# A change to a kernel

A Trainium2 kernel in Tile for eight cores. Each change is traced through the code before it is run; then its result is given, and at the end why.

## The inputs

From the reference program:

~~~python
kernel_name = 'mk_seq_postln_d1_jaxref_r8_99d7b2'
~~~

The reference program's inputs, by name, type and shape, before any split over the cores:

~~~text
L0_attn_x: bfloat16 [32, 256, 128]
L0_attn_qkv_w: bfloat16 [384, 128]
L0_attn_qkv_b: bfloat16 [384]
L0_attn_proj_w: bfloat16 [128, 128]
L0_attn_proj_b: bfloat16 [128]
L0_ffn_ln1_w: bfloat16 [128]
L0_ffn_c_attn_w: bfloat16 [128, 384]
L0_ffn_c_proj_w: bfloat16 [128, 128]
L0_ffn_ln2_w: bfloat16 [128]
L0_ffn_router_w: bfloat16 [128, 8]
L0_ffn_w1: bfloat16 [128, 2048]
L0_ffn_w2: bfloat16 [2048, 128]
~~~

## The kernel

This version passes the check below.

~~~python
import math
import numpy as np
import ml_dtypes
from concourse import mybir
import concourse.bass as bass
BF = mybir.dt.bfloat16
F16 = mybir.dt.float16
F32 = mybir.dt.float32
U32 = mybir.dt.uint32
ALU = mybir.AluOpType
ACTF = mybir.ActivationFunctionType
AX = mybir.AxisListType
NB = 4
SC = 1.0 / math.sqrt(8.0)
EPS = 1e-5
RL_MIN, RL_MAX = 1e-30, 1e30
def input_shard_spec():
    return {"L0_attn_x": (("core_a", "core_b", "hbm"), None, None)}
def _consts():
    bf = ml_dtypes.bfloat16
    c = {}
    pos = np.arange(256, dtype=np.float64)
    inv = 1.0 / 10000.0 ** (np.arange(0, 8, 2) / 8.0)
    ang = pos[:, None] * inv[None, :]
    cos = np.repeat(np.cos(ang), 2, axis=1)
    sin = np.repeat(np.sin(ang), 2, axis=1)
    sin[:, 0::2] *= -1.0
    cs = np.stack([cos, sin], 1).reshape(2, 128, 16).transpose(1, 0, 2).reshape(128, 32)
    r = np.arange(128)
    mk = np.zeros((128, 6), np.float32)
    for j in range(2):
        mk[:, j] = (r // 16) % 2 == j
    for j in range(4):
        mk[:, 2 + j] = (r // 8) % 4 == j
    hm = np.zeros((128, 8, 8), np.float32)
    for h in range(8):
        hm[h * 16 : h * 16 + 8, h, :] = 1.0
    iota = np.tile(np.arange(8, dtype=np.float32), (128, 1))
    c["cf"] = np.concatenate([cs, mk, hm.reshape(128, 64), iota], 1).astype(np.float32)
    tri = (r[None, :] >= r[:, None]).astype(np.float32)
    pool = np.zeros((128, 8), np.float32)
    pool[r, r % 8] = 1.0
    ones0 = np.zeros((128, 128), np.float32)
    ones0[0] = 1.0
    c["cb"] = np.concatenate([np.eye(128, dtype=np.float32), ones0], 1).astype(bf)
    c["cb2"] = np.concatenate([np.tile(tri, (1, 4)), pool], 1).astype(bf)
    il = np.zeros((128, 2, 2, 128), np.float16)
    for t in range(2):
        for s in range(2):
            for p in range(128):
                q = 2 * p + s - 128 * t
                if 0 <= q < 128:
                    il[q, t, s, p] = 1.0
    c["ch"] = np.concatenate([np.eye(128, dtype=np.float16), il.reshape(128, 512)], 1)
    return c
def kernel(tc, ins, outs):
    nc = tc.nc
    out = outs[0]
    ins = {k: v[tuple(slice(None) for _ in v.shape)] for k, v in ins.items()}
    x = ins["L0_attn_x"]
    cst = {k: nc.inline_tensor(v, name="c_" + k) for k, v in _consts().items()}
    V, S, G, T, SY = nc.vector, nc.scalar, nc.gpsimd, nc.tensor, nc.sync
    with (
        tc.sbuf_pool(name="const", bufs=1) as cp,
        tc.sbuf_pool(name="pers", bufs=1) as pp,
        tc.sbuf_pool(name="work", bufs=3) as wp,
        tc.sbuf_pool(name="ptile", bufs=7) as ptp,
        tc.sbuf_pool(name="hpool", bufs=6) as hp,
        tc.psum_pool(name="psS", bufs=2) as psS,
        tc.psum_pool(name="psA", bufs=1) as psA,
        tc.psum_pool(name="psM", bufs=2) as psM,
        tc.psum_pool(name="psZ", bufs=1) as psZ,
    ):
        def load(name, ap, shape, dt, eng=SY):
            t = cp.tile(shape, dt, name=name)
            eng.dma_start(out=t[:], in_=ap)
            return t
        xs = pp.tile([128, 8, 128], BF, name="xs")
        xr = x.rearrange("b (t p) c -> p b t c", p=128)
        xsv = xs[:].rearrange("p (b t) c -> p b t c", t=2)
        SY.dma_start(out=xsv[:, 0], in_=xr[:, 0])
        cb = load("cb", cst["cb"][:, :], [128, 256], BF, S)
        qkvw = cp.tile([128, 3, 128], BF, name="qkvw")
        SY.dma_start(out=qkvw[:], in_=ins["L0_attn_qkv_w"].rearrange("(k p) c -> p k c", p=128))
        brow = cp.tile([128, 384], BF, name="brow")
        prow = cp.tile([128, 128], BF, name="prow")
        G.memset(brow[:], 0.0)
        G.memset(prow[:], 0.0)
        S.dma_start(out=brow[0:1, :], in_=ins["L0_attn_qkv_b"].unsqueeze(0))
        cf = load("cf", cst["cf"][:, :], [128, 110], F32, S)
        ch = load("ch", cst["ch"][:, :], [128, 640], F16)
        cb2 = load("cb2", cst["cb2"][:, :], [128, 520], BF)
        SY.dma_start(out=xsv[:, 1:4], in_=xr[:, 1:4])
        ident, ones0 = cb[:, 0:128], cb[:, 128:256]
        ident16, ilv = ch[:, 0:128], ch[:, 128:640].rearrange("p (t s q) -> p t s q", t=2, s=2)
        csv, mk, hm, iota8 = cf[:, 0:32].rearrange("p (t k d) -> p t k d", t=2, k=2), cf[:, 32:38], cf[:, 38:102], cf[:, 102:110]
        tri, pool8 = cb2[:, 0:512], cb2[:, 512:520]
        pw = cp.tile([128, 128], BF, name="pw")
        SY.dma_start(out=pw[:], in_=ins["L0_attn_proj_w"][:, :])
        SY.dma_start(out=prow[0:1, :], in_=ins["L0_attn_proj_b"].unsqueeze(0))
        lnw = cp.tile([128, 2], BF, name="lnw")
        SY.dma_start(out=lnw[:, 0:1], in_=ins["L0_ffn_ln1_w"].unsqueeze(1))
        SY.dma_start(out=lnw[:, 1:2], in_=ins["L0_ffn_ln2_w"].unsqueeze(1))
        caw = cp.tile([128, 384], BF, name="caw")
        SY.dma_start(out=caw[:], in_=ins["L0_ffn_c_attn_w"][:, :])
        cpw = cp.tile([128, 128], BF, name="cpw")
        SY.dma_start(out=cpw[:], in_=ins["L0_ffn_c_proj_w"][:, :])
        rtw = cp.tile([128, 8], BF, name="rtw")
        SY.dma_start(out=rtw[:], in_=ins["L0_ffn_router_w"][:, :])
        w1 = cp.tile([128, 2048], BF, name="w1")
        SY.dma_start(out=w1[:], in_=ins["L0_ffn_w1"][:, :])
        w2 = cp.tile([128, 16, 128], BF, name="w2")
        SY.dma_start(out=w2[:], in_=ins["L0_ffn_w2"].rearrange("(k p) c -> p k c", p=128))
        lnwf = cp.tile([128, 2], F32, name="lnwf")
        mhalf = cp.tile([128, 2], F32, name="mhalf")
        econ = cp.tile([128, 2], F32, name="econ")
        caws = cp.tile([128, 384], F16, name="caws")
        w1s = cp.tile([128, 2048], F16, name="w1s")
        rtws = cp.tile([128, 8], F16, name="rtws")
        sh1 = cp.tile([128, 1], F32, name="sh1")
        sh2 = cp.tile([128, 1], F32, name="sh2")
        va = []
        for i in range(8):
            t = pp.tile([128, 2, 16, 9], F16, name=f"va{i}")
            va.append(t)
        rl_all = pp.tile([128, 8, 32], F32, name="rl_all")
        xT = pp.tile([128, 8, 128], BF, name="xT")
        wcat = cp.tile([128, 3, 128], BF, name="wcat")
        pwT = cp.tile([128, 128], F16, name="pwT")
        qka = [pp.tile([128, 2, 32, 16], F16, name=f"qka{i}") for i in range(2)]
        kwa = [pp.tile([128, 2, 16, 16], F16, name=f"kwa{i}") for i in range(2)]
        cna = [pp.tile([128, 2, 16, 16], F16, name=f"cna{i}") for i in range(2)]
        kq1 = [pp.tile([128, 2, 4, 256], F16, name=f"kq1{i}") for i in range(3)]
        kq2 = [pp.tile([128, 4, 256], F16, name=f"kq2{i}") for i in range(4)]
        qms = [pp.tile([128, 2, 2, 256], F16, name=f"qm{i}") for i in range(3)]
        qm2s = [pp.tile([128, 4, 256], F16, name=f"qm2{i}") for i in range(3)]
        x1s = [pp.tile([128, 2, 128], F16, name=f"x1{i}") for i in range(4)]
        xn1T = [pp.tile([128, 2, 128], F16, name=f"xn1T{i}") for i in range(4)]
        xn2T = [pp.tile([128, 2, 128], F16, name=f"xn2T{i}") for i in range(4)]
        z2s = [pp.tile([128, 2, 128], F16, name=f"z2{i}") for i in range(4)]
        gates = [pp.tile([128, 8, 2], F32, name=f"gt{i}") for i in range(4)]
        fins = [pp.tile([128, 258 if i == 2 else 256], BF, name=f"fin{i}") for i in range(4)]
        everys = [pp.tile([128, 8, 258 if i == 2 else 256], BF, name=f"every{i}") for i in range(4)]
        avs, zps = {}, {}
        sh0 = cp.tile([128, 1], F32, name="sh0")
        cmask = cp.tile([128, 128], F32, name="cmask")
        sel = cp.tile([128, 16, 128], BF, name="sel")
        onec = cp.tile([128, 1], BF, name="onec")
        def qka_init(i, eng):
            eng.memset(qka[i][:], 0.0)
            eng.memset(qka[i][:, :, 16:32, 8:9], 1.0)
        def rstd(dst, var, n):
            e = wp.tile([128, n], F32, name="rse")
            G.tensor_scalar(out=e[:], in0=var, scalar1=EPS, scalar2=1.0, op0=ALU.add, op1=ALU.mult)
            G.tensor_tensor(out=dst, in0=e[:], in1=mhalf[:, 0:n], op=ALU.pow)
        def prep_late():
            G.tensor_copy(out=lnwf[:], in_=lnw[:])
            pt = psM.tile([128, 128], BF, name="m")
            T.transpose(pt[:], pw[:], ident)
            V.tensor_copy(out=pwT[:], in_=pt[:])
            yield
            G.tensor_scalar(out=caws[:], in0=caw[:], scalar1=lnwf[:, 0:1], scalar2=1.0, op0=ALU.mult, op1=ALU.mult)
            yield
        def prep_moe():
            G.tensor_scalar(out=rtws[:], in0=rtw[:], scalar1=lnwf[:, 1:2], scalar2=1.0, op0=ALU.mult, op1=ALU.mult)
            for k in range(8):
                G.tensor_scalar(out=w1s[:, 256 * k : 256 * k + 256], in0=w1[:, 256 * k : 256 * k + 256],
                                scalar1=lnwf[:, 1:2], scalar2=1.0, op0=ALU.mult, op1=ALU.mult)
                yield
        def zero(eng, *aps):
            for ap in aps:
                eng.memset(ap, 0.0)
                yield
        def stageA1(b, exact=False):
            qk, kw, cn, kq, vb = qka[b % 2], kwa[b % 2], cna[b % 2], kq1[b % 3], va[b]
            E = V if b == 0 else G
            copy = S.copy if b < 2 else V.tensor_copy
            pt = psM.tile([128, 2, 128], BF, name="m")
            for t in range(2):
                T.transpose(pt[:, t, :], xs[:, 2 * b + t, :], ident)
            V.tensor_copy(out=xT[:, 2 * b : 2 * b + 2, :], in_=pt[:])
            if b == 0:
                pt = psM.tile([128, 3, 128], BF, name="m")
                for k in range(3):
                    T.transpose(pt[:, k, :], qkvw[:, k, :], ident)
                V.tensor_copy(out=wcat[:, 0:2], in_=pt[:, 0:2])
                S.copy(out=wcat[:, 2], in_=pt[:, 2])
            yield
            for t in range(2):
                ps = psM.tile([128, 384], F32, name="m")
                T.matmul(ps[:], lhsT=xT[:, 2 * b + t, :], rhs=wcat[:].rearrange("p k c -> p (k c)"), start=True, stop=False)
                T.matmul(ps[:], lhsT=ones0, rhs=brow[:], start=False, stop=True)
                t1 = wp.tile([128, 32, 8], F32, name="t1")
                t2 = wp.tile([128, 32, 8], F32, name="t2")
                pv = ps[:, 0:256].rearrange("p (h d) -> p h d", d=8)
                V.tensor_tensor(out=t1[:], in0=pv, in1=csv[:, t, 0, :].unsqueeze(1).to_broadcast([128, 32, 8]), op=ALU.mult)
                for o in range(2):
                    V.tensor_tensor(out=t2[:, :, o:8:2], in0=pv[:, :, 1 - o : 8 : 2],
                                    in1=csv[:, t, 1, o:8:2].unsqueeze(1).to_broadcast([128, 32, 4]), op=ALU.mult)
                copy(out=vb[:, t, :, 0:8], in_=ps[:, 256:384].rearrange("p (h d) -> p h d", d=8))
                E.tensor_tensor(out=qk[:, t, :, 0:8], in0=t1[:], in1=t2[:], op=ALU.add)
                if b > 0:
                    yield
            kk = qk[:, :, 16:32, 0:8]
            sq = wp.tile([128, 2, 16, 8], F32, name="sq")
            E.tensor_tensor(out=sq[:], in0=kk, in1=kk, op=ALU.mult)
            if b > 0:
                yield
            if b > 1:
                yield
            ps = psM.tile([128, 4, 256], F16, name="m")
            for t in range(2):
                for k in range(4):
                    T.transpose(
                        ps[:, k, 128 * t : 128 * t + 128],
                        qk[:, t, 8 * k : 8 * k + 8, :].rearrange("p h e -> p (h e)"), ident16)
            qkT = wp.tile([128, 4, 256], F16, name="qkT")
            copy(out=qkT[:], in_=ps[:])
            if not exact:
                n1 = wp.tile([128, 32], F32, name="n1")
                n2 = wp.tile([128, 32], F32, name="n2")
                n3 = wp.tile([128, 32], F32, name="n3")
                if b > 1:
                    yield
                V.tensor_reduce(out=n1[:], in_=sq[:].rearrange("p t h d -> p (t h) d"), axis=AX.X, op=ALU.add)
                V.tensor_tensor(out=n2[:], in0=n1[:], in1=n1[:], op=ALU.mult)
                V.tensor_scalar(out=n3[:], in0=n2[:], scalar1=40000.0, scalar2=None, op0=ALU.add)
                V.reciprocal(out=n3[:], in_=n3[:])
                V.tensor_tensor(out=n2[:], in0=n2[:], in1=n3[:], op=ALU.mult)
                for t in range(2):
                    E.tensor_tensor(
                        out=kw[:, t, :, 0:8], in0=qk[:, t, 16:32, 0:8],
                        in1=n2[:, 16 * t : 16 * t + 16].unsqueeze(2).to_broadcast([128, 16, 8]), op=ALU.mult)
            if b > 1:
                yield
            for g in range(4):
                (S.copy if b == 0 else V.tensor_copy)(
                    out=kq[32 * g : 32 * g + 32, :, g, :], in_=qkT[32 * g : 32 * g + 32, 2:4, :])
            qc = qkT[:, 0:2, :]
            if not exact:
                yield
                if b > 0:
                    yield
                ps = psM.tile([128, 2, 8], F32, name="m")
                for u in range(2):
                    for t in range(2):
                        T.matmul(ps[:, u, :], lhsT=kw[:, t, 8 * u : 8 * u + 8, :].rearrange("p h e -> p (h e)"),
                                 rhs=pool8, start=(t == 0), stop=(t == 1))
                kg = wp.tile([128, 2, 8, 8], F16, name="kg")
                for u in range(2):
                    V.tensor_tensor(
                        out=kg[:, u, :, :], in0=ps[:, u, :].unsqueeze(1).to_broadcast([128, 8, 8]),
                        in1=hm.rearrange("p (h g) -> p h g", g=8), op=ALU.mult)
                yield
                ps = psM.tile([128, 2, 2, 64], F32, name="m")
                for t in range(2):
                    for u in range(2):
                        T.matmul(ps[:, t, u, :], lhsT=qkT[:, u, 128 * t : 128 * t + 128],
                                 rhs=kg[:, u, :, :].rearrange("p h g -> p (h g)"), start=True, stop=True)
                V.tensor_reduce(
                    out=cn[:, :, :, 8], in_=ps[:].rearrange("p t u (h g) -> p t (u h) g", g=8),
                    axis=AX.X, op=ALU.max, negate=True)
                yield
                ps = psM.tile([128, 2, 256], F16, name="m")
                for t in range(2):
                    for u in range(2):
                        T.transpose(ps[:, u, 128 * t : 128 * t + 128],
                                    cn[:, t, 8 * u : 8 * u + 8, :].rearrange("p h e -> p (h e)"), ident16)
                qct = wp.tile([128, 2, 256], F16, name="qc")
                V.tensor_tensor(out=qct[:], in0=ps[:], in1=qkT[:, 0:2, :], op=ALU.add)
                qc = qct[:]
            for j in range(2):
                V.tensor_scalar(out=qms[b % 3][:, :, j, :], in0=qc, scalar1=mk[:, j : j + 1], scalar2=None, op0=ALU.mult)
            yield
        def add_shift(dst, h, ex, q0, last):
            for k, part in enumerate(ex):
                rhs = part[:, q0:256]
                if len(dst.shape) == 3:
                    rhs = rhs.rearrange("p (t q) -> p t q", t=2)
                T.matmul(dst, lhsT=sel[:, h, :], rhs=rhs, start=False, stop=last and k == 1)
        def row_max(b, causal):
            nm = wp.tile([128, 2, 16], F32, name="nm", bufs=1)
            for t in range(2):
                for c in range(4):
                    ps = psS.tile([128, 4, 256], F32, name="s")
                    for e in range(4):
                        if causal:
                            T.matmul(ps[:, e, :], lhsT=qm2s[b % 3][:, e, 128 * t : 128 * t + 128], rhs=kq2[b][:, c, :],
                                     start=True, stop=True)
                        else:
                            u, g, j = c // 2, 2 * (c % 2) + e // 2, e % 2
                            T.matmul(ps[:, e, :], lhsT=qms[b % 3][:, u, j, 128 * t : 128 * t + 128],
                                     rhs=kq1[b % 3][:, u, g, :], start=True, stop=True)
                    src, n = ps, 256
                    if causal:
                        src, n = wp.tile([128, 4, 256], F32, name="cs4", bufs=1), 128 * (t + 1)
                        if t:
                            V.tensor_copy(out=src[:, :, 0:128], in_=ps[:, :, 0:128])
                        V.tensor_tensor(out=src[:, :, 128 * t : n], in0=ps[:, :, 128 * t : n],
                                        in1=cmask[:].unsqueeze(1).to_broadcast([128, 4, 128]), op=ALU.add)
                    V.tensor_reduce(out=nm[:, t, 4 * c : 4 * c + 4], in_=src[:, :, 0:n], axis=AX.X, op=ALU.max, negate=True)
            hi = wp.tile([128, 2, 128], BF, name="nmh", bufs=1)
            lo = wp.tile([128, 2, 128], BF, name="nml", bufs=1)
            G.memset(hi[:], 0.0)
            G.memset(lo[:], 0.0)
            V.tensor_copy(out=hi[:, :, 0:16], in_=nm[:])
            V.tensor_tensor(out=lo[:, :, 0:16], in0=nm[:], in1=hi[:, :, 0:16], op=ALU.subtract)
            parts = []
            for k, src in enumerate((hi, lo)):
                ps = psM.tile([128, 2, 128], BF, name="m")
                for t in range(2):
                    T.transpose(ps[:, t, :], src[:, t, :], ident)
                d = wp.tile([128, 256], BF, name=f"nmT{k}", bufs=1)
                V.tensor_copy(out=d[:], in_=ps[:].rearrange("p t q -> p (t q)"))
                parts.append(d)
            return parts
        def exact_pass():
            G.memset(sh0[:], 0.0)
            G.memset(cmask[:], 0.0)
            G.affine_select(out=cmask[:], in_=cmask[:], pattern=[[-1, 128]], compare_op=ALU.is_ge, fill=-1e30,
                            base=0, channel_multiplier=1)
            for h in range(16):
                V.tensor_copy(out=sel[:, h, :], in_=ident[:, h : h + 1].to_broadcast([128, 128]))
            for b in range(NB):
                for _ in stageA1(b, exact=True):
                    pass
                ex = row_max(b, False)
                for i in range(8):
                    iterB1(b, i, ex)()
                for _ in stageC1(b):
                    pass
                ex = row_max(b, True)
                for i in range(8):
                    later, mask = iterB2(b, i, ex)
                    mask()
                    later()
                for _ in stageC2(b):
                    pass
                for q in range(4):
                    for f in iterD(b, q):
                        f()
                for _ in stageE(b):
                    pass
            for b in range(NB):
                store(b)
        def check_range():
            ok = wp.tile([128, 2], F32, name="ok", bufs=1)
            rl = rl_all[:].rearrange("p s h -> p (s h)")
            V.tensor_reduce(out=ok[:, 0:1], in_=rl, axis=AX.X, op=ALU.min)
            yield
            V.tensor_reduce(out=ok[:, 1:2], in_=rl, axis=AX.X, op=ALU.max)
            yield
            G.tensor_scalar(out=ok[:, 0:1], in0=ok[:, 0:1], scalar1=RL_MIN, scalar2=1.0, op0=ALU.is_gt, op1=ALU.mult)
            G.tensor_scalar(out=ok[:, 1:2], in0=ok[:, 1:2], scalar1=RL_MAX, scalar2=1.0, op0=ALU.is_lt, op1=ALU.mult)
            G.tensor_tensor(out=fins[2][:, 256:257], in0=ok[:, 0:1], in1=ok[:, 1:2], op=ALU.mult)
            G.tensor_copy(out=fins[2][:, 257:258], in_=fins[2][:, 256:257])
            yield
        def newav(b):
            avs[b] = psA.tile([128, 2, 16, 9], F32, name="av")
        def iterB1(b, i, ex=None):
            u, g = i // 4, i % 4
            s = psS.tile([128, 2, 512], F32, name="s")
            for kb in range(2):
                T.matmul(s[:, kb, :], lhsT=kq1[b % 3][:, u, g, 128 * kb : 128 * kb + 128],
                         rhs=qms[b % 3][:, u, :, :].rearrange("p j q -> p (j q)"), start=True, stop=ex is None)
                for j in range(2 if ex else 0):
                    add_shift(s[:, kb, 256 * j : 256 * j + 256], 8 * u + 2 * g + j, ex, 0, j == 1)
            p = ptp.tile([128, 2, 2, 256], BF, name="p")
            S.activation(out=p[:].rearrange("p k j q -> p (k j q)"), in_=s[:].rearrange("p k q -> p (k q)"),
                         func=ACTF.Exp, bias=sh0[:, 0:1] if ex else sh1[:, 0:1], scale=SC)
            def later():
                if i == 0:
                    newav(b)
                av = avs[b]
                for j in range(2):
                    h = 8 * u + 2 * g + j
                    for qb in range(2):
                        for kb in range(2):
                            T.matmul(av[:, qb, h, :], lhsT=p[:, kb, j, 128 * qb : 128 * qb + 128],
                                     rhs=va[b][:, kb, h, :], start=(kb == 0), stop=(kb == 1))
            return later
        def iterB2(b, i, ex=None):
            g, jp = i // 2, i % 2
            vv, kq = va[4 + b], kq2[b]
            s = psS.tile([128, 1024], F32, name="s")
            q2 = qm2s[b % 3][:, 2 * jp : 2 * jp + 2, :]
            T.matmul(s[:, 0:512].rearrange("p (t j q) -> p t j q", t=2, j=2), lhsT=kq[:, g, 0:128],
                     rhs=q2.rearrange("p j (t q) -> p t j q", t=2), start=True, stop=ex is None)
            for j in range(2 if ex else 0):
                add_shift(s[:, 0:512].rearrange("p (t j q) -> p t j q", t=2, j=2)[:, :, j, :], 4 * g + 2 * jp + j, ex, 0, j == 1)
            T.matmul(s[:, 512:768].rearrange("p (j q) -> p j q", j=2), lhsT=kq[:, g, 128:256],
                     rhs=q2[:, :, 128:256], start=True, stop=ex is None)
            for j in range(2 if ex else 0):
                add_shift(s[:, 512 + 128 * j : 640 + 128 * j], 4 * g + 2 * jp + j, ex, 128, j == 1)
            p = ptp.tile([128, 3, 2, 128], BF, name="p")
            S.activation(out=p[:].rearrange("p a j q -> p (a j q)"), in_=s[:, 0:768], func=ACTF.Exp, bias=sh0[:, 0:1] if ex else sh2[:, 0:1], scale=SC)
            def mask():
                if jp == 0:
                    V.tensor_tensor(
                        out=p[:, 0:3:2, :, :].rearrange("p a j q -> p a (j q)"),
                        in0=p[:, 0:3:2, :, :].rearrange("p a j q -> p a (j q)"),
                        in1=tri.rearrange("p (a f) -> p a f", a=2), op=ALU.mult)
                else:
                    G.affine_select(
                        out=p[:, 0, :, :], in_=p[:, 0, :, :], pattern=[[0, 2], [1, 128]],
                        compare_op=ALU.is_ge, fill=0.0, base=0, channel_multiplier=-1)
                    V.tensor_tensor(
                        out=p[:, 2, :, :].rearrange("p j q -> p (j q)"), in0=p[:, 2, :, :].rearrange("p j q -> p (j q)"),
                        in1=tri[:, 0:256], op=ALU.mult)
            def later():
                if i == 0:
                    newav(4 + b)
                av = avs[4 + b]
                for j in range(2):
                    h = 4 * g + 2 * jp + j
                    T.matmul(av[:, 0, h, :], lhsT=p[:, 0, j, :], rhs=vv[:, 0, h, :], start=True, stop=True)
                    T.matmul(av[:, 1, h, :], lhsT=p[:, 1, j, :], rhs=vv[:, 0, h, :], start=True, stop=False)
                    T.matmul(av[:, 1, h, :], lhsT=p[:, 2, j, :], rhs=vv[:, 1, h, :], start=False, stop=True)
            return later, mask
        def iterD(b, q):
            xf = xn2T[b][:].rearrange("p t q -> p (t q)")
            s = psS.tile([128, 4, 256], F32, name="s")
            for f in range(4):
                T.matmul(s[:, f, :], lhsT=w1s[:, 128 * (4 * q + f) : 128 * (4 * q + f) + 128], rhs=xf, start=True, stop=True)
            h = hp.tile([128, 4, 256], F16, name="h")
            S.activation(out=h[:].rearrange("p f q -> p (f q)"), in_=s[:].rearrange("p f q -> p (f q)"), func=ACTF.Gelu)
            pr = hp.tile([128, 2, 2, 128], F16, name="pr")
            def later():
                ps = psM.tile([128, 2, 2, 128], F32, name="m")
                for e in range(2):
                    for t in range(2):
                        for f in range(2):
                            T.matmul(ps[:, e, t, :], lhsT=h[:, 2 * e + f, t:256:2],
                                     rhs=w2[:, 4 * q + 2 * e + f, :], start=(f == 0), stop=(f == 1))
                V.tensor_tensor(out=pr[:], in0=ps[:],
                                in1=gates[b][:, 2 * q : 2 * q + 2, :].unsqueeze(3).to_broadcast([128, 2, 2, 128]), op=ALU.mult)
                if b < 3:
                    G.tensor_tensor(out=pr[:, 0], in0=pr[:, 0], in1=pr[:, 1], op=ALU.add)
            def last():
                if q == 0:
                    z = psZ.tile([128, 2, 128], F32, name="z") if b % 2 == 1 else psA.tile([128, 2, 128], F32, name="av")
                    zps[b] = z
                    for s2 in range(2):
                        for t in range(2):
                            T.matmul(z[:, s2, :], lhsT=ilv[:, t, s2, :], rhs=z2s[b][:, t, :], start=(t == 0 and s2 == 0), stop=False)
                z = zps[b]
                n = 1 if b < 3 else 2
                for e in range(n):
                    T.matmul(z[:].rearrange("p t c -> p (t c)"), lhsT=ident16, rhs=pr[:, e].rearrange("p t c -> p (t c)"),
                             start=False, stop=(q == 3 and e == n - 1))
            return later, last
        def attn_norm(av, slot, yT):
            rl = rl_all[:, slot, :].rearrange("p (t h) -> p t h", t=2)
            V.reciprocal(out=rl, in_=av[:, :, :, 8])
            y = wp.tile([128, 2, 128], F16, name="y")
            V.tensor_tensor(
                out=y[:].rearrange("p t (h d) -> p (t h) d", d=8),
                in0=av[:].rearrange("p t h d -> p (t h) d")[:, :, 0:8],
                in1=rl_all[:, slot, :].unsqueeze(2).to_broadcast([128, 32, 8]), op=ALU.mult)
            yield
            ps = psM.tile([128, 2, 128], F16, name="m")
            for t in range(2):
                T.transpose(ps[:, t, :], y[:, t, :], ident16)
            V.tensor_copy(out=yT[:], in_=ps[:])
            yield
        def stats(src):
            st = wp.tile([128, 2, 6], F32, name="st")
            mv = wp.tile([128, 2, 2], F32, name="mv")
            for t in range(2):
                V.bn_stats(out=st[:, t, :], in_=src[:, t, :])
            for t in range(2):
                V.bn_aggr(out=mv[:, t, :], in_=st[:, t, :])
            r = wp.tile([128, 2], F32, name="r")
            rstd(r[:], mv[:, :, 1], 2)
            return mv, r
        def norm(dst, src, mv, r):
            for t in range(2):
                V.tensor_scalar(out=dst[:, t, :], in0=src[:, t, :], scalar1=mv[:, t, 0:1], scalar2=r[:, t : t + 1],
                                op0=ALU.subtract, op1=ALU.mult)
        def stageC1(b):
            yT = wp.tile([128, 2, 128], F16, name="yT")
            yield from attn_norm(avs[b], 2 * b, yT)
            z = psZ.tile([128, 2, 128], F32, name="z")
            for t in range(2):
                T.matmul(z[:, t, :], lhsT=yT[:, t, :], rhs=pwT[:], start=True, stop=False)
                T.matmul(z[:, t, :], lhsT=ident, rhs=xs[:, 2 * b + t, :], start=False, stop=False)
                T.matmul(z[:, t, :], lhsT=ones0, rhs=prow[:], start=False, stop=True)
            mv, r = stats(z)
            yield
            v2 = wp.tile([128, 2], F32, name="v2")
            G.tensor_tensor(out=v2[:], in0=r[:], in1=r[:], op=ALU.mult)
            G.tensor_scalar(out=v2[:], in0=v2[:], scalar1=-EPS, scalar2=1.0 + EPS, op0=ALU.mult, op1=ALU.add)
            yield
            r2 = wp.tile([128, 2], F32, name="r2")
            G.tensor_tensor(out=r2[:], in0=v2[:], in1=mhalf[:], op=ALU.pow)
            yield
            x1 = x1s[b]
            norm(x1, z, mv, r)
            xn = wp.tile([128, 2, 128], F16, name="xn")
            yield
            yield
            for t in range(2):
                V.tensor_scalar(out=xn[:, t, :], in0=x1[:, t, :], scalar1=r2[:, t : t + 1], scalar2=None, op0=ALU.mult)
            yield
            ps = psM.tile([128, 2, 128], F16, name="m")
            for t in range(2):
                T.transpose(ps[:, t, :], xn[:, t, :], ident16)
            xt = xn1T[b]
            V.tensor_copy(out=xt[:], in_=ps[:])
            yield
            xf = xt[:].rearrange("p t q -> p (t q)")
            ps = psM.tile([128, 2, 256], F32, name="m")
            for k in range(2):
                T.matmul(ps[:, k, :], lhsT=caws[:, 128 * k : 128 * k + 128], rhs=xf, start=True, stop=True)
            qk2 = wp.tile([128, 2, 256], F16, name="qk2")
            V.tensor_copy(out=qk2[:], in_=ps[:])
            yield
            for g in range(4):
                V.tensor_copy(out=kq2[b][32 * g : 32 * g + 32, g, :], in_=qk2[32 * g : 32 * g + 32, 1, :])
            yield
            for j in range(4):
                V.tensor_scalar(out=qm2s[b % 3][:, j, :], in0=qk2[:, 0, :], scalar1=mk[:, 2 + j : 3 + j], scalar2=None, op0=ALU.mult)
            yield
            ps = psM.tile([128, 2, 128], F32, name="m")
            for t in range(2):
                T.matmul(ps[:, t, :], lhsT=xt[:, t, :], rhs=caws[:, 256:384], start=True, stop=True)
            V.tensor_copy(out=va[4 + b][:, :, :, 0:8], in_=ps[:].rearrange("p t (h d) -> p t h d", d=8))
            yield
        def stageC2(b):
            yT = wp.tile([128, 2, 128], F16, name="yT")
            yield from attn_norm(avs[4 + b], 2 * b + 1, yT)
            z = psZ.tile([128, 2, 128], F32, name="z")
            for t in range(2):
                T.matmul(z[:, t, :], lhsT=yT[:, t, :], rhs=cpw[:], start=True, stop=False)
                T.matmul(z[:, t, :], lhsT=ident16, rhs=x1s[b][:, t, :], start=False, stop=True)
            mv, r = stats(z)
            V.tensor_tensor(out=z2s[b][:], in0=z[:], in1=x1s[b][:], op=ALU.add)
            yield
            yield
            yield
            xn = wp.tile([128, 2, 128], F16, name="xn")
            norm(xn, z, mv, r)
            yield
            ps = psM.tile([128, 2, 128], F16, name="m")
            for t in range(2):
                T.transpose(ps[:, t, :], xn[:, t, :], ident16)
            xt = xn2T[b]
            V.tensor_copy(out=xt[:], in_=ps[:])
            yield
            ps = psM.tile([128, 2, 8], F32, name="m")
            for t in range(2):
                T.matmul(ps[:, t, :], lhsT=xt[:].rearrange("p t q -> p (t q)")[:, t:256:2], rhs=rtws[:], start=True, stop=True)
            lg = wp.tile([128, 2, 8], F32, name="lg")
            V.tensor_copy(out=lg[:], in_=ps[:])
            mx = wp.tile([128, 2, 8], F32, name="mx")
            ix = wp.tile([128, 2, 8], U32, name="ix")
            for t in range(2):
                V.max(out=mx[:, t, :], in_=lg[:, t, :])
            d = wp.tile([128, 2], F32, name="gd")
            V.tensor_tensor(out=d[:], in0=mx[:, :, 1], in1=mx[:, :, 0], op=ALU.subtract)
            e2 = wp.tile([128, 2], F32, name="ge")
            G.tensor_tensor(out=e2[:], in0=econ[:], in1=d[:], op=ALU.pow)
            for t in range(2):
                V.max_index(out=ix[:, t, :], in_max=mx[:, t, :], in_values=lg[:, t, :])
            ixf = wp.tile([128, 2, 2], F32, name="ixf")
            V.tensor_copy(out=ixf[:], in_=ix[:, :, 0:2])
            yield
            if b < 3:
                yield
            g = wp.tile([128, 2, 2], F32, name="gg")
            g1 = wp.tile([128, 2], F32, name="g1")
            V.tensor_scalar(out=g1[:], in0=e2[:], scalar1=1.0, scalar2=None, op0=ALU.add)
            V.reciprocal(out=g[:, :, 0], in_=g1[:])
            V.tensor_tensor(out=g[:, :, 1], in0=e2[:], in1=g[:, :, 0], op=ALU.mult)
            gt = gates[b]
            gb = wp.tile([128, 8, 2], F32, name="gb")
            for t in range(2):
                G.tensor_scalar(out=gt[:, :, t], in0=iota8, scalar1=ixf[:, t, 0:1], scalar2=g[:, t, 0:1], op0=ALU.is_equal, op1=ALU.mult)
                G.tensor_scalar(out=gb[:, :, t], in0=iota8, scalar1=ixf[:, t, 1:2], scalar2=g[:, t, 1:2], op0=ALU.is_equal, op1=ALU.mult)
            G.tensor_tensor(out=gt[:], in0=gt[:], in1=gb[:], op=ALU.add)
            yield
        def stageE(b):
            mv, r = stats(zps[b])
            yield
            yield
            if b == 0:
                yield
            norm(fins[b][:, 0:256].rearrange("p (t c) -> p t c", t=2), zps[b], mv, r)
            yield
            send(b)
            yield
        def send(b):
            every, fin = everys[b], fins[b]
            with tc.collective(replica_groups=[list(range(8))], shared_outs=[every[:]], sems=1) as cc:
                (recv,) = cc.sems
                cc.remote_dma_broadcast_einops(
                    every[:], fin[:], remote_sem=recv, repeat="R p f -> S p R f")
                cc.wait_inc(recv, 16, acquire=[every[:]])
        def store(b):
            ov = out[:, :, :].rearrange("(r b) (p t) c -> b p r (t c)", b=NB, t=2)
            SY.dma_start(out=ov[b, :, 0:4], in_=everys[b][:, 0:4, 0:256])
            SY.dma_start(out=ov[b, :, 4:8], in_=everys[b][:, 4:8, 0:256])
        ET = mybir.EngineType
        with tc.manual_schedule(engines={ET.PE, ET.Activation, ET.DVE, ET.Pool}):
            qka_init(0, V)
            G.memset(kwa[0][:], 0.0)
            G.memset(cna[0][:], 0.0)
            V.memset(kq1[0][:], 0.0)
            G.memset(sh1[:], -25.0)
            G.memset(sh2[:], -20.0)
            G.memset(mhalf[:], -0.5)
            G.memset(econ[:], math.e)
            G.memset(onec[:], 1.0)
            for i in range(4):
                G.memset(va[i][:, :, :, 8:9], 1.0)
            qka_init(1, G)
            G.memset(kwa[1][:], 0.0)
            G.memset(cna[1][:], 0.0)
            a0, a1 = stageA1(0), stageA1(1)
            next(a0)
            next(a0)
            G.memset(kq1[1][:], 0.0)
            for _ in a0:
                next(a1)
            stream = [("B1", b, i) for b in range(4) for i in range(8)]
            stream += [("B2", b, i) for b in range(4) for i in range(8)]
            stream += [("D", b, i) for b in range(4) for i in range(4)]
            starts = {}
            def begin(at, gen, then=0):
                starts.setdefault(at, []).append((gen, then))
            begin(0, a1)
            begin(0, zero(G, kq1[2][:]))
            begin(0, prep_late())
            begin(2, stageA1(2))
            begin(6, prep_moe())
            begin(11, stageA1(3))
            begin(14, zero(G, *(kq2[i][:] for i in range(4))))
            for b in range(4):
                begin(8 * b + 10 + (b > 2), stageC1(b), (19, 26, 32, 37)[b])
                begin(43 + 8 * b + (b < 3), stageC2(b))
                begin(64 + 4 * b + (8 if b < 3 else 7), stageE(b))
            for i in range(4, 8):
                G.memset(va[i][:, :, :, 8:9], 1.0)
            begin(72, check_range())
            due, active = {}, []
            it = 0
            while it < len(stream) or active or any(k >= it for k in due) or any(k >= it for k in starts):
                if it < len(stream):
                    kind, b, i = stream[it]
                    if kind == "D":
                        l1, l2 = iterD(b, i)
                        due.setdefault(it + 2, []).append(l1)
                        due.setdefault(it + (5 if it == 68 else 4 if it < 78 else 3), []).append(l2)
                    else:
                        if kind == "B1":
                            l, lag = iterB1(b, i), 2
                        else:
                            (l, m), lag = iterB2(b, i), 4
                            due.setdefault(it + 1, []).append(m)
                        due.setdefault(it + lag + (i == 0), []).append(l)
                for f in due.pop(it, []):
                    f()
                new = starts.pop(it, [])
                for a in new + [a for a in active if it >= a[1]]:
                    if next(a[0], "end") == "end":
                        if a in active:
                            active.remove(a)
                    elif a in new:
                        active.append(a)
                it += 1
            okr = wp.tile([128, 1], F32, name="okr", bufs=1)
            okb = wp.tile([128, 1], BF, name="okb", bufs=1)
            flag = wp.tile([1, 1], mybir.dt.int32, name="flag", bufs=1)
            V.tensor_reduce(out=okr[:], in_=everys[2][:, :, 256], axis=AX.X, op=ALU.min)
            V.tensor_copy(out=okb[:], in_=okr[:])
            ps = psM.tile([1, 1], F32, name="m")
            T.matmul(ps[:], lhsT=okb[:], rhs=onec[:], start=True, stop=True)
            V.tensor_scalar(out=flag[:], in0=ps[:], scalar1=127.5, scalar2=None, op0=ALU.is_lt)
        for b in range(NB):
            store(b)
        redo = nc.values_load(flag[0:1, 0:1], min_val=0, max_val=1)
        with tc.If(redo > 0, preferred_fallthrough_block=False):
            exact_pass()
~~~

## The check

Each version is built for the chip and then run in the instruction-level simulator with its race detector on. The run must end, and the outputs must be finite and agree with the reference within bounds. A version can fail by a data race, a semaphore race, a deadlock, NaN or inf, wrong values, a read of memory that it has not written, or a refusal by the build. The simulator fills memory that was never written with NaN and refuses most reads of bytes that still belong to an earlier tile. Tile gives a tile its slot at its first write; tiles of one tag take their slots in the order in which the code first writes them, while other ready work may be reordered; a deadlock over slots is found when the kernel is built.

## Change 1, to the kernel above

~~~diff
--- before.py
+++ after.py
@@ -434,8 +434,6 @@
                                      rhs=w2[:, 4 * q + 2 * e + f, :], start=(f == 0), stop=(f == 1))
                 V.tensor_tensor(out=pr[:], in0=ps[:],
                                 in1=gates[b][:, 2 * q : 2 * q + 2, :].unsqueeze(3).to_broadcast([128, 2, 2, 128]), op=ALU.mult)
-                if b < 3:
-                    G.tensor_tensor(out=pr[:, 0], in0=pr[:, 0], in1=pr[:, 1], op=ALU.add)
             def last():
                 if q == 0:
                     z = psZ.tile([128, 2, 128], F32, name="z") if b % 2 == 1 else psA.tile([128, 2, 128], F32, name="av")
@@ -444,7 +442,7 @@
                         for t in range(2):
                             T.matmul(z[:, s2, :], lhsT=ilv[:, t, s2, :], rhs=z2s[b][:, t, :], start=(t == 0 and s2 == 0), stop=False)
                 z = zps[b]
-                n = 1 if b < 3 else 2
+                n = 2
                 for e in range(n):
                     T.matmul(z[:].rearrange("p t c -> p (t c)"), lhsT=ident16, rhs=pr[:, e].rearrange("p t c -> p (t c)"),
                              start=False, stop=(q == 3 and e == n - 1))
@@ -638,7 +636,7 @@
             for b in range(4):
                 begin(8 * b + 10 + (b > 2), stageC1(b), (19, 26, 32, 37)[b])
                 begin(43 + 8 * b + (b < 3), stageC2(b))
-                begin(64 + 4 * b + (8 if b < 3 else 7), stageE(b))
+                begin(64 + 4 * b + 7, stageE(b))
             for i in range(4, 8):
                 G.memset(va[i][:, :, :, 8:9], 1.0)
             begin(72, check_range())
@@ -650,7 +648,7 @@
                     if kind == "D":
                         l1, l2 = iterD(b, i)
                         due.setdefault(it + 2, []).append(l1)
-                        due.setdefault(it + (5 if it == 68 else 4 if it < 78 else 3), []).append(l2)
+                        due.setdefault(it + max(3, (68, 73, 0, 0)[b] - it), []).append(l2)
                     else:
                         if kind == "B1":
                             l, lag = iterB1(b, i), 2
~~~

### Trace

1. Hunks in order.
   - `later` in `iterD`: the Pool add of `pr[:, 1]` into `pr[:, 0]` goes (tag `pr`, SBUF fp16).
   - `last`: `n = 2` for every b, so two accumulating matmuls per q into `zps[b]`.
   - `stageE` starts at 71, 75, 79, 83 instead of 72, 76, 80, 83.
   - The due time of `last` becomes `it + max(3, (68,73,0,0)[b] - it)`. This touches `av` (psA, one slot), `z` (psZ, one slot) and the life of `pr`.

2. Removed add. Does a reader still expect the sum in `pr[:, 0]`? The only reader is `last`, which with n=2 multiplies both `pr[:, 0]` and `pr[:, 1]` by `ident16` into z. The sum now forms in fp32 PSUM instead of fp16. The waits that left were V to Pool and Pool to PE on `pr`. Tile derives a V to PE wait from the write `V.tensor_tensor(out=pr[:]...)`.

3. Flags. `start` is true only for t==0, s2==0 of the q=0 seeding. z is 2*128*4 = 1024 bytes, within one bank. The Trainium skill's PSUM page says a start matmul clears the bits over the whole 2 KiB bank on the quadrants written, and later ones overwrite where clear and add where set. The s2=1 half is therefore overwritten first and then added to. `stop` falls on q=3, e=1 only, the last matmul of the group.

4. Due times by hand; D items have it = 64..79.
   - b=0: 64→68, 65→68, 66→69, 67→70.
   - b=1: 68→73, 69→73, 70→73, 71→74.
   - b=2: 75, 76, 77, 78.
   - b=3: 79, 80, 81, 82.

   `later` runs at it+2: 66..69, 70..73, 74..77, 78..81. Every `last` comes at least one trip after its own `later`. In due[73] the list is q=0, 1, 2 of b=1, followed by `later` of 71; q=2's `later` ran at 72. The q=0 call creates `zps[b]` first in each case.

5. Does `stageE` read a finished z? Last accumulations are at 70, 74, 78, 82; the stats calls are at 71, 75, 79, 83. Each comes one trip later.

6. Slot `av`: is z0 first written before its predecessor is done? `avs[7]` takes its last `later` at 63+4=67. `stageC2(3)` starts at 67, after the due calls, and its first call holds both the reciprocal and the y multiply. z0 is first written at 68, which is after them.

7. z2 uses the same slot and is first written at 75. `stageE(0)` runs stats at 71, bare yields at 72 and 73 (the third through `if b == 0`), and norm at 74. The last reader of z0 is issued in trip 74, ahead of the matmul in 75. The margin is one trip, but a full one.

8. Slot `z`: `stageC2(3)` calls give 67 attn_norm, 68 transposes, 69 z and stats, 70 and 71 idle, 72 `norm(xn, z, ...)`. z1 is first written at 73. `stageE(1)` has stats at 75, idle 76, norm 77; z3 is first written at 79. Both successors follow the last reader, so the manual order on PE and DVE holds no backward wait.

9. Tag `pr`, six slots: item k is first written at 66+k and needs item k-6 consumed. Item 6 at 72 needs item 0 (68). Item 10 at 76 needs item 4 (73). Item 11 at 77 needs item 5 (73). `h` is untouched, being freed at it+2.

10. Tags `mv` and `r`, three slots: C2(3) at 69 (read 72), E0 at 71 (read 74), E1 at 75 (read 77), E2 at 79. Three slots cover the overlap.

11. Other producers: `gates[3]` comes in C2(3)'s ninth call, at 75, and its first reader is at 78. `xn2T[3]` is written at 73 and read at 76. `z2s[3]` is written at 69 and read at 79. `fins[2]` columns 256:258 are written by `check_range` at 74; `send(2)` comes at 82. Sends are at 75, 78, 82, 86, still in order b=0..3 on every core.

12. `exact_pass` calls `later` then `last` in turn, so n=2 works there as well. The loop condition still reaches 83 through `starts`.

13. Weighing: no fault was found. The riskiest access is z2's first matmul at 75 in the single `av` slot; it is closed by `norm(fins[b]...)` of b=0 being issued at 74. The forecast is that the version passes.

Verdict before the run: it passes the check (chance of passing: 93 in 100).

### Result

The version passed the check.

## Why change 1 passed

A near version deadlocked:

~~~text
concourse.bass_interp.DeadlockException: Deadlock detected!
Tile av_1811 (needed by I-1812, InstMatmult from kernel.py::443) is waiting for a slot of tag 'av' (without tag= or offset=, a tile's tag is its name) of pool 'psA' (bufs=1); all of that tag's slots are held by av_1666.
If the tiles on a line above must be live at the same time, raise bufs= for their tag or give some of them another tag.
Core 0, ins I-1813, InstMatmult from kernel.py::443 deadlocked waiting for instruction I-1812, InstMatmult from kernel.py::443 to start in instruction I-1813
[cut]
~~~

From that version to this one:

~~~diff
--- before.py
+++ after.py
@@ -649,5 +649,5 @@
                         l1, l2 = iterD(b, i)
                         due.setdefault(it + 2, []).append(l1)
-                        due.setdefault(it + max(3, 73 - it if b == 1 else 0), []).append(l2)
+                        due.setdefault(it + max(3, (68, 73, 0, 0)[b] - it), []).append(l2)
                     else:
                         if kind == "B1":
~~~

The place most easily broken is tag `av` of pool `psA`, opened with `bufs=1`. `avs[7]` and z0 share its one slot. `avs[7]` takes its last matmuls at 63+4=67, and `begin(43 + 8 * b + (b < 3), stageC2(b))` starts b=3 at 67. That first call issues both readers of `avs[7]`, the reciprocal and the y multiply, but only after the due calls of trip 67.

The differing line decides where z0 begins. In the near version b=0 gave max(3, 0), so `last` of item 64 fell at 67, between the final `later` of B2 and `later` of item 65. On PE, z0's first matmul then stood before the matmuls of item 65's `later`. On DVE, item 65's `V.tensor_tensor(out=pr[:], in0=ps[:]` stood before the reciprocal. z0 waited for the slot, the slot for the DVE readers, those for the `pr` multiply, and that for matmuls behind z0 on PE. The message shows av_1811, needed by I-1812, waiting while av_1666 is held; line 443 is the seeding matmul of z, and the differing line moves only the `last` of item 64, so av_1811 is z0 and av_1666 is `avs[7]`, the tile before it in the one slot.

Now `(68, 73, 0, 0)[b] - it` gives 4 for item 64, so z0 starts at 68, after the readers. The rule comes from the code (`bufs=1`, `tc.manual_schedule`) and the message.

On a chip. No chip run of this version is shown, and a pass in the simulator leaves that open.

The trace in hindsight. The forecast was right. Step 6 decided it: avs[7] is read in trip 67 and z0 is first written at 68. Steps 7 and 8 close the other handovers: norm of b=0 at 74 before z2 at 75, norm of `stageC2(3)` at 72 before z1 at 73, norm of b=1 at 77 before z3 at 79. The recount agrees with the due times, the six `pr` slots and the sends at 75, 78, 82 and 86. The result settles that the build finds no slot cycle and that two fp32 accumulations per item agree within bounds. Step 6 did not say that a start at 67 would close a cycle through item 65; the near version's run shows that a deadlock follows there.

To carry over. When a change moves work inside a manual schedule, recount for each single-slot tag the trip of the next tile's first write against the trip that issues the last reader of the old one, and within a shared trip check the order of the due calls and the stage calls.
